# A change to a kernel

A Trainium2 kernel in raw Bass. Each change is traced through the code before it is run; then its result is given, and at the end why.

## The kernel

This version passes the check below. Parts that the changes do not touch are left out, as marked.

~~~python
from collections import namedtuple
from contextlib import ExitStack
import concourse.bass as bass
from concourse import mybir
F32 = mybir.dt.float32
F32R = mybir.dt.float32r
BF16 = mybir.dt.bfloat16
U32 = mybir.dt.uint32
ALU = mybir.AluOpType
ACT = mybir.ActivationFunctionType
AX = mybir.AxisListType
P = 128
H, DH, WIN = 16, 8, 64
HALF = DH // 2
STRIP = 64
# ... lines 16 to 21 left out
PW = 2 * P
NX = 4
NU = PW // P * H // 4
NEG = -1e30
NE, NGR, TOPG, TOPK = 32, 8, 4, 4
# ... lines 27 to 32 left out
def constants(N, T):
    import numpy as np
    cap = max(1, int(N / NE * TOPK * 1.25))
    p = np.arange(P)
    theta = (1.0 / np.float32(10000.0) ** (np.arange(HALF, dtype=np.float32) / np.float32(HALF))).astype(np.float32)
    dim = p // H
    freq = (np.arange(T).astype(np.float32)[None, :] * theta[dim % HALF][:, None]).astype(np.float32)
    sign = np.where(dim < HALF, -1.0, 1.0)[:, None]
    kb = np.arange(P)[None, :]
    head_rows = np.zeros((P, NG), np.float32)
    for s in range(NS):
        for part in range(2):
            head_rows[STRIP * s + part * NG:STRIP * s + (part + 1) * NG] = np.eye(NG)
    fields = {
        "ident": np.eye(P),
        "before": (p[:, None] < p[None, :]),
        "maskq": np.where((kb > p[:, None] % WIN) & (kb <= p[:, None] % WIN + WIN), 0.0, NEG),
        "eye2": (kb % WIN == p[:, None] % WIN),
        "head_rows": head_rows,
        "zero": np.zeros((P, 1)),
        "pen": np.where(p % STRIP == PEN_ROW, NEG, 0.0)[:, None],
        "numbers": np.tile(np.arange(NE), (P, 1)),
        "first": np.tile(np.arange(NE) * (cap // P), (P, 1)),
        "limit": np.tile((np.arange(NE) + 1) * cap, (P, 1)),
        "pair": ((p[:, None, None] * (N // P) + np.arange(N // P)[None, :, None]) * TOPK + np.arange(TOPK)).reshape(P, -1),
        "cos": np.cos(freq),
        "sin": np.sin(freq) * sign,
    }
    at, where = 0, {}
    for name, a in fields.items():
        where[name] = (at, a.shape[1])
        at += a.shape[1]
    return np.concatenate([np.asarray(a, np.float32) for a in fields.values()], 1), where, cap
def block_kernel(nc, x, w_qkv, w_out, group_c, expert_c, bias, w_g, w_u, w_d, s_g, s_u, s_d, const, out, where, cap):
    BT, T, D = x.shape
    N = BT * T
    NT = N // P
    NP = N // PW
    NSLOT = NE * cap
    ST = cap // P
    ROW = D + 2
    OOB = float(1 << 20)
    QK_SCALE = float(DH) ** -0.5
    CH = cap // 2
    TAB = where["cos"][0]
    NM = N // 512
    DRAIN = 3
    EARLY = 6
    NR = 16
    CSTEPS = 2
    GROUPS = ((0, 2), (2, 4), (4, 12), (12, 20), (20, 28), (28, 32))
    def group_of(n):
# ... lines 85 to 93 stand in the diff
    slots_d = nc.dram_tensor("expert_slots", [NSLOT, ROW], F32, kind="Internal").ap()
    pairs_d = nc.dram_tensor("pair_results", [N * TOPK, D], F32, kind="Internal").ap()
    q_d = nc.dram_tensor("rotated_queries", [NP, NPART, DH, NS, NG * PW], BF16, kind="Internal").ap()
    k_d = nc.dram_tensor("rotated_keys", [NP, NPART, DH, NS, NG * (WIN + PW)], BF16, kind="Internal").ap()
    slots_v = slots_d.rearrange("(e p j) c -> e p (j c)", p=P, j=ST)
    pairs_v = pairs_d.rearrange("(p t k) d -> t p (k d)", p=P, k=TOPK)
    with ExitStack() as ctx:
        def sb(name, shape, dt=F32, stack=None):
            return (stack or ctx).enter_context(nc.sbuf_tensor(name, shape, dt))
        def sem(name):
            return ctx.enter_context(nc.semaphore(name))
        bank_pairs = [ctx.enter_context(nc.psum_tensor(f"banks{i}", [P, 2, 512], F32)) for i in range(4)]
        bank = [bank_pairs[i // 2][:, i % 2] for i in range(8)]
        x_all = sb("x_all", [P, NT, D])
# ... lines 108 to 110 left out
        def field(name):
            at, n = where[name]
            return cst[:, at:at + n]
        ident = field("ident")
        numbers = field("numbers")
        pair = field("pair")
        wqkv = sb("wqkv", [P, 3 * D])
        wp = sb("wp", [P, 2, D])
        wsw = sb("wsw", [P, 2, D])
        wout = sb("wout", [P, D])
        ident_b = sb("ident_b", [P, P], BF16)
        before_b = sb("before_b", [P, P], BF16)
        ones_b = sb("ones_b", [P, P], BF16)
# ... lines 124 to 126 left out
        mT = sb("mT", [P, PW], BF16)
        cent = sb("cent", [NGR + NE, D])
        cent_sq = sb("cent_sq", [NGR + NE, D])
# ... lines 130 to 145 left out
        xn = sb("xn", [P, 2, D])
        ta = sb("ta", [P, 2, PW])
        tb = sb("tb", [P, 2, PW])
        rr = sb("rr", [P, 2, PW])
        r1 = sb("r1", [P, 2, PW])
        parts = sb("parts", [P, 2, 3, 2, WIN + PW], BF16)
# ... lines 152 to 156 left out
        on = sb("on", [P, 2, D])
        oT = sb("oT", [P, PW])
        xfe = sb("xfe", [P, NB, 2, TOPK, ROW])
# ... lines 160 to 163 left out
        gi8 = sb("gi8", [P, 2, 8], U32)
# ... lines 165 to 168 left out
        ei8 = sb("ei8", [P, 2, 8], U32)
        ed4 = sb("ed4", [P, 2, TOPK])
        ex4 = sb("ex4", [P, 2, TOPK])
        exs = sb("exs", [P, 2])
        exr = sb("exr", [P, 2])
        oh = sb("oh", [P, 2, TOPK, NE])
        oh2 = sb("oh2", [P, 2, 2, NE])
        sum2 = sb("sum2", [P, NE])
        marks = sb("marks", [P, 2, 3, NE], BF16)
        over = sb("over", [P, 2, NE])
        place = sb("place", [P, 2, NE])
        ohp = sb("ohp", [P, 2, TOPK, NE])
        sidx = sb("sidx", [P, NB, 2, TOPK], U32)
        sgw = sb("sgw", [P, FF])
        suw = sb("suw", [P, FF])
# ... lines 184 to 190 stand in the diff
        yidx = sb("yidx", [P, 2, ST], U32)
        with ExitStack() as attention_only:
            qS = sb("qS", [P, NX, NG, PW], BF16, attention_only)
            kS = sb("kS", [P, NX, NG, WIN + PW], BF16, attention_only)
            pt = sb("pt", [P, NU, 512], F32, attention_only)
            vals = sb("vals", [P, 2, 2, 2, H, 32], F32, attention_only)
        wgu_parts = sb("wgu_parts", [P, 2, 2, 2, FF], F32R)
        xgT_parts = sb("xgT_parts", [P, 2, 2, cap], F32R)
        hact = sb("hact", [P, 2, 2, cap])
        sact = sb("sact", [P, 2, 2, 512])
        yout = sb("yout", [P, 2, ST, D])
        rload = sb("rload", [P, NR, TOPK, D])
        results = [rload[:, 2 * c:2 * c + 2] for c in range(NR // 2)]
        names = """const_loaded tab_loaded x_first x_next x_loaded wqkv_loaded attn_w_loaded w_loaded cent_loaded fill_done zero_done
        zeroed cent_sum cent_len cent_unit centT_done centT_evac casts pick_cast fills swapped strip_fill strip_pen key_lead
        st1_done mv1_done ve1_ready n_pow off1_ready xn_ready xnT_done xnT_evac proj_done rope_c rope_s rope_sum split_hi split_rest split_mid split_lo
        qk_written v_done v_evac v_prev vals_zero p1_scores p1_reduced negm mT_done mT_evac
        p2_scores exp_done pv_done pv_evac pvT_done recip onorm oT_done oT_evac wout_done x1_ready ln2 powers_set w_pow off2_ready unit_ready xf_ready xf_copied
        xfT_done xfT_evac router_done sc_ready route gate_exp gate_done marks_added sel_ready acc_ready pos_done
        pos_read slots slot_ready sh_gu sh_act sh_mul sh_down sh_added
        xgT_done xgT_hi xgT_lo wgu_hi wgu_lo gu_done h_act h_mul down_done y_evac ypair_ready yidx_ready half_sum comb_step stored""".split()
        S = namedtuple("Semaphores", names)(*[sem(n) for n in names])
        strips = [sem(f"strips{b}") for b in range(NX)]
        filled = [sem(f"filled{b}") for b in range(len(FILL_ROWS) - 1)]
        dispatched = [sem(f"dispatched{b}") for b in range(NB)]
        wgu_arrived = [sem(f"wgu_arrived{b}") for b in range(2)]
        wdn_arrived = [sem(f"wdn_arrived{b}") for b in range(2)]
        xg_arrived = [sem(f"xg_arrived{b}") for b in range(2)]
        y_sent = [sem(f"y_sent{b}") for b in range(2)]
        r_arrived = [sem(f"r_arrived{b}") for b in range(NR // 2)]
        def wait(eng, s, value):
            if not (isinstance(value, int) and value < 1):
                eng.wait_ge(s, value)
        def hold(eng):
            eng.nop(nofuse=True)
        def attention_steps(step):
            for tau in range(-1, NP + 6):
                step(*[tau - k if 0 <= tau - k < NP else None for k in (-1, 0, 2, 3, 4, 5, 6)])
        def lagged_steps(eng, step, count, ahead):
            FIRST = 3
            LAST = FIRST + (count - 1 - FIRST) // 2 * 2
            lags = range(-1 if ahead else 0, 2)
            def straight(n):
                step(*[tile_of((n - k) // 2, (n - k) % 2) if 0 <= n - k < count else None for k in lags])
            for n in range(-1 if ahead else 0, FIRST):
                straight(n)
            with eng.Fori(0, (LAST - FIRST) // 2) as i:
                for c in range(2):
                    step(*[tile_of(i + (FIRST + c - k) // 2, (FIRST + c - k) % 2) for k in lags])
            for n in range(LAST, count + 1):
                straight(n)
        block = ctx.enter_context(nc.Block())
        @block.sync
        def _(sp):
            sp.dma_start(x_all[:, 0:4, :], x_v[:, 0:4, :]).then_inc(S.x_first, 16)
            sp.dma_start(cst[:, :], const[:, 0:TAB]).then_inc(S.const_loaded, 16)
            sp.dma_start(x_all[:, 4:12, :], x_v[:, 4:12, :]).then_inc(S.x_next, 16)
            sp.dma_start(tabs[:, :, :], const[:, TAB:TAB + 2 * T].rearrange("p (w t) -> p w t", w=2))\
              .then_inc(S.tab_loaded, 16)
            sp.wait_ge(S.wqkv_loaded, 16)
            sp.dma_start(x_all[:, 12:NT, :], x_v[:, 12:NT, :]).then_inc(S.x_loaded, 16)
            def load_wgu(e, c):
                sp.dma_start(wgu[:, c, 0], w_g[e]).then_inc(wgu_arrived[c], 16)
                sp.dma_start(wgu[:, c, 1], w_u[e]).then_inc(wgu_arrived[c], 16)
            def load_wdn(e, c):
# ... lines 256 to 273 stand in the diff
                        sp.wait_ge(S.key_lead, m + 1)
                    rows = to[m, first:first + step * (count - 1) + 1:step].rearrange("n d s (g t) -> (d s g) n t", g=NG)
# ... lines 276 to 282 stand in the diff
                write_part(m, 0)
                sp.wait_ge(S.split_mid, m + 1)
                write_part(m, 1)
                sp.wait_ge(S.split_lo, m + 1)
                write_part(m, 2)
                wait(sp, S.p2_scores, NU * (m - NX + 1))
                sp.wait_ge(S.qk_written, 16 * 6 * (m + 1))
                if m == 0:
                    sp.wait_ge(S.strip_pen, 1)
                for strip, given in ((qS, q_d), (kS, k_d)):
# ... lines 293 to 302 stand in the diff
                    sp.dma_start(sdw[:, :, :], s_d.rearrange("(c p) n -> p c n", c=2)).then_inc(S.w_loaded, 16)
# ... lines 304 to 311 stand in the diff
                load_slots(e, e)
            def reload(e, c):
                sp.wait_ge(S.xgT_done, 2 * (e - 1))
                sp.wait_ge(S.ypair_ready, e - 1)
                load_slots(e, c)
                sp.wait_ge(S.wgu_lo, e - 1)
                load_wgu(e, c)
            def reload_down(e, c):
                sp.wait_ge(S.down_done, e - 1)
                load_wdn(e, c)
            reload(2, 0)
            with sp.Fori(0, (NE - 4) // 2) as i:
# ... lines 324 to 329 left out
            for b in range(2):
                sp.wait_ge(y_sent[b], 16 * ST * (NE // 2))
            sp.wait_ge(S.zeroed, 16 * NZERO)
            pairs_in = pairs_d.rearrange("(p t k) d -> p t (k d)", p=P, k=TOPK)
            def load_results(q):
                c = q % (NR // 2)
                sp.dma_start(results[c].rearrange("p t k d -> p (t k d)"),
# ... lines 337 to 339 left out
            for q in range(NR // 2, NT // 2):
                sp.wait_ge(S.comb_step, CSTEPS * (q - NR // 2 + 1))
                load_results(q)
        @block.gpsimd
        def _(pool):
            g = nc.gpsimd
            g.memset(mhalf[:, :], -0.5).then_inc(S.cent_len, 1)
# ... lines 347 to 355 stand in the diff
                pool.wait_ge(S.ve1_ready, group + 1)
                pool.wait_ge(S.cent_len, 1)
                g.tensor_tensor(pn[:, first:last], ve1[:, first:last], mhalf[:, 0:last - first], ALU.pow).then_inc(S.n_pow, 1)
            first_power(0)
            first_power(1)
            pool.wait_ge(S.cent_sum, 1)
            g.tensor_scalar(cent_n[:, 1:2], cent_n[:, 0:1], 1e-24, None, ALU.max).then_inc(S.cent_len, 1)
# ... lines 363 to 365 left out
            g.memset(zero[:, :], 0.0).then_inc(S.zero_done, 1)
# ... lines 367 to 370 left out
            def step(n, f, p, s, w, r, z):
                y = z - 1 if z is not None and 0 < z and z - 1 + 4 < NP else None
# ... lines 373 to 385 left out
                def marked():
# ... lines 387 to 390 left out
                    g.tensor_tensor(oh2[:, :, :, :], oh[:, :, 0:2], oh[:, :, 2:TOPK], ALU.add).then_inc(S.marks_added, 1)
                    pool.wait_ge(S.marks_added, 2 * r + 1)
                    m = marks[:, r % 2]
                    g.tensor_tensor(m[:, 1:3], oh2[:, :, 0], oh2[:, :, 1], ALU.add).then_inc(S.sel_ready, 1)
                    pool.wait_ge(S.sel_ready, r + 1)
                    wait(pool, S.acc_ready, r)
                    g.tensor_tensor(sum2[:, :], m[:, 1], m[:, 2], ALU.add).then_inc(S.marks_added, 1)
                    pool.wait_ge(S.marks_added, 2 * r + 2)
                    g.tensor_tensor(marks[:, 1 - r % 2, 0], m[:, 0], sum2[:, :], ALU.add).then_inc(S.acc_ready, 1)
                def ready(m):
                    if m < len(FILL_ROWS) - 1:
                        pool.wait_ge(filled[m], 16 * NFILL)
                    pool.wait_ge(S.xf_copied, m + 1)
                    pool.wait_ge(S.xf_ready, 2 * m + 2)
                    pool.wait_ge(S.gate_done, 2 * m + 2)
                    pool.wait_ge(S.slot_ready, m + 1)
                    hold(pool)
                def behind(signal, value):
                    pool.wait_ge(signal, value)
                    hold(pool)
                def lengths_raised():
# ... lines 412 to 417 left out
                if p is None and z is not None:
# ... lines 419 to 427 left out
                    elif w is not None:
# ... lines 429 to 435 left out
                    elif r is not None:
# ... lines 437 to 480 left out
            pool.wait_ge(S.zeroed, 16 * NZERO)
            def scatter(e, c, more):
                pool.wait_ge(S.yidx_ready, e + 1)
                for j in range(ST):
                    if j == 3 and more:
                        pool.wait_ge(S.h_mul, 4 * e + 8)
                    pool.wait_ge(S.y_evac, ST * e + (j + 1))
# ... lines 488 to 498 left out
        def _(act):
            a = nc.scalar
            act.dma_start(wqkv[:, :], w_qkv).then_inc(S.wqkv_loaded, 16)
            act.dma_start(cent[0:NGR, :], group_c).then_inc(S.cent_loaded, 16)
            act.dma_start(cent[NGR:NGR + NE, :], expert_c).then_inc(S.cent_loaded, 16)
            act.dma_start(wout[:, :], w_out).then_inc(S.attn_w_loaded, 16)
            act.dma_start(bias_b[:, :], bias.rearrange("(o e) -> o e", o=1).broadcast_to([P, NE]))\
               .then_inc(S.attn_w_loaded, 16)
            act.wait_ge(S.cent_loaded, 32)
            a.activation(cent_sq[:, :], cent[:, :], ACT.Square, accum_out=cent_n[:, 0:1]).then_inc(S.cent_sum, 1)
            act.wait_ge(S.const_loaded, 16)
            a.copy(vals[:, :, :, :, :, :].rearrange("p x j b h c -> p (x j b h c)"),
                   field("zero").broadcast_to([P, 2 * 2 * 2 * H * 32])).then_inc(S.vals_zero, 1)
            def shared_silu(m, halves=(0, 1)):
                for h in halves:
                    act.wait_ge(S.sh_gu, 4 * m + (2 * h + 1))
                    wait(act, S.sh_down, m - 1)
                    a.activation(sact[:, m % 2, h], bank[h][:, :], ACT.Silu).then_inc(S.sh_act, 1)
            def step(n, f, p, s, w, r, z):
# ... lines 518 to 529 left out
                def turned_out():
                    act.wait_ge(S.xfT_done, r + 1)
                    a.copy(xfT_all[:, r * PW:(r + 1) * PW], bank[5][:, 0:PW]).then_inc(S.xfT_evac, 1)
# ... lines 533 to 537 left out
                if f is not None:
                    act.wait_ge(S.xnT_done, f + 1)
                    a.copy(xT_all[:, WIN + f * PW:WIN + (f + 1) * PW], bank[5][:, 0:PW]).then_inc(S.xnT_evac, 1)
# ... lines 541 to 547 left out
                if r is not None:
                    act.wait_ge(S.off2_ready, r + 1)
                    wait(act, dispatched[r % NB], 16 * 2 * TOPK * (r // NB))
# ... lines 551 to 565 left out
                if w is not None:
                    act.wait_ge(S.oT_done, w + 1)
                    a.copy(oT[:, :], bank[7][:, 0:PW]).then_inc(S.oT_evac, 1)
                if w == NP - 1:
                    shared_silu(0, (1,))
                if f is not None:
                    lead = parts[:, f % 2, :, 1, 0:WIN]
                    wait(act, S.qk_written, 16 * 6 * (f - 1))
                    if f % NX:
                        act.wait_ge(S.split_lo, f)
                        a.copy(lead, parts[:, 1 - f % 2, :, 1, PW:]).then_inc(S.key_lead, 1)
                    else:
                        a.copy(lead, field("zero").unsqueeze(2).broadcast_to([P, 3, WIN])).then_inc(S.key_lead, 1)
# ... lines 579 to 611 left out
                if f == 1:
                    a.copy(pick[:, :, :], field("head_rows").unsqueeze(2).broadcast_to([P, NG, P])).then_inc(S.pick_cast, 1)
                exponentials(1, 1)
                if p is not None:
                    act.wait_ge(S.mT_done, p + 1)
                    wait(act, S.p2_scores, NU * p)
                    a.copy(mT[:, :], bank[7][:, :].bitcast(BF16)[:, 0:PW]).then_inc(S.mT_evac, 1)
# ... lines 619 to 621 left out
            def expert_step(en, e, ed):
                def silu(ch):
                    for h in range(2):
                        act.wait_ge(S.gu_done, 8 * e.n + (4 * ch + 2 * h + 1))
                        a.activation(hact[:, e.b, h, ch * CH:(ch + 1) * CH], bank[2 + h][:, 0:CH], ACT.Silu)\
                         .then_inc(S.h_act, 1)
                if en is not None:
                    act.wait_ge(wgu_arrived[en.b], 32 * (en.half + 1))
                    wait(act, S.gu_done, 8 * (en.n - 1))
                    a.copy(wgu_parts[:, en.b, 0], wgu[:, en.b]).then_inc(S.wgu_hi, 1)
                if e is not None:
                    wait(act, S.down_done, e.n - 1)
                    silu(0)
                if ed is not None:
                    act.wait_ge(S.down_done, ed.n + 1)
                    wait(act, y_sent[ed.b], 16 * ST * ed.half)
                    act.wait_ge(S.ypair_ready, ed.n + 1)
                    hold(act)
                    for j in range(ST):
                        a.activation(yout[:, ed.b, j], bank[6 + j // 4][:, j % 4 * D:(j % 4 + 1) * D], ACT.Copy,
                                     scale=ypair[:, ed.b, j, 1:2]).then_inc(S.y_evac, 1)
# ... lines 643 to 652 left out
        def _(pe):
            mm = nc.tensor.matmul
            pe.wait_ge(S.const_loaded, 16)
            pe.wait_ge(S.wqkv_loaded, 16)
            def shared_gate_up(m, halves=(0, 1)):
# ... lines 658 to 662 left out
                for h in halves:
                    cols = slice(h * P, (h + 1) * P)
                    wait(pe, S.sh_act, 2 * m + (h - 1) if m else 0)
                    mm(bank[h][:, :], sgw[:, cols], xfT_all[:, m * 512:(m + 1) * 512], start=True, stop=True).then_inc(S.sh_gu, 1)
                    wait(pe, S.sh_mul, 2 * m + (h - 1) if m else 0)
                    mm(bank[2 + h][:, :], suw[:, cols], xfT_all[:, m * 512:(m + 1) * 512], start=True, stop=True)\
                      .then_inc(S.sh_gu, 1)
            def shared_down(m):
                pe.wait_ge(S.sh_mul, 2 * m + 2)
                if m == 0:
                    pe.wait_ge(S.onorm, NP)
                if m == 1:
                    pe.wait_ge(S.x1_ready, NP)
                wait(pe, S.sh_added, m - 1)
# ... lines 677 to 680 left out
                last.then_inc(S.sh_down, 1)
            def step(n, f, p, s, w, r, z):
                def first_scores(j, c):
# ... lines 684 to 692 left out
                    for st in range(NS):
                        rows = slice(STRIP * st, STRIP * (st + 1))
# ... lines 695 to 698 left out
                    for i in range(4):
                        for st in range(NS):
                            rows = slice(STRIP * st, STRIP * (st + 1))
# ... lines 702 to 709 left out
                def second_scores(j, c):
                    u = NU * s + 4 * j + NS * c
                    if u == 0:
                        pe.wait_ge(S.pick_cast, 1)
                        pe.wait_ge(S.fills, 3)
                        pe.wait_ge(S.attn_w_loaded, 16 * 2)
# ... lines 716 to 718 left out
                    for st in range(NS):
                        rows = slice(STRIP * st, STRIP * (st + 1))
# ... lines 721 to 723 left out
                    for i in range(4):
                        for st in range(NS):
                            rows = slice(STRIP * st, STRIP * (st + 1))
                            mm(bank[2 + st][:, i * P:(i + 1) * P], pick[rows, 4 * c + i, :], mT[rows, j * P:(j + 1) * P],
                               start=False, stop=False, skip_group_check=True)
                    for i in range(4):
                        for hb in range(2):
                            for st in range(NS):
                                rows = slice(STRIP * st, STRIP * (st + 1))
# ... lines 733 to 772 left out
                def projection():
                    if z is not None:
                        pe.wait_ge(S.pos_read, z + 1)
# ... lines 776 to 814 left out
                if w is not None:
                    pe.wait_ge(S.pv_evac, 2 * w + 2)
                    pe.wait_ge(S.mT_evac, min(w + 2, NP))
# ... lines 818 to 823 left out
                if z is not None:
                    pe.wait_ge(S.sel_ready, z + 1)
                    wait(pe, S.acc_ready, z)
                    pe.wait_ge(S.v_evac, 3 * min(z + 4, NP))
# ... lines 828 to 863 left out
                if w is not None:
                    pe.wait_ge(S.oT_evac, w + 1)
                    for j in range(2):
                        last = mm(bank[7][:, PW + j * D:PW + (j + 1) * D], oT[:, j * P:(j + 1) * P], wout[:, :],
                                  start=True, stop=True)
                    last.then_inc(S.wout_done, 1)
                if w == NP - 1:
                    shared_gate_up(1, (0,))
                elif r is not None:
                    tokens_turned()
                if r == NP - 1:
# ... lines 875 to 877 left out
                if p is not None:
                    if f is not None:
                        pe.wait_ge(S.rope_c, f + 1)
                    if z is not None:
                        pe.wait_ge(S.pos_read, z + 1)
                    wait(pe, S.v_evac, 3 * p)
                    for j in range(2):
                        at = WIN + p * PW + j * P
                        last = mm(bank[4][:, j * D:(j + 1) * D], xT_all[:, at:at + P], wqkv[:, 2 * D:3 * D],
# ... lines 887 to 890 left out
                if r is not None and w != NP - 1:
                    routed()
                if r == NP - 1:
# ... lines 894 to 900 left out
                    if w is not None:
                        pe.wait_ge(S.x1_ready, w + 1)
                    for j in range(2):
                        last = nc.tensor.transpose(bank[7][:, :].bitcast(BF16)[:, j * P:(j + 1) * P],
                                                   mp[:, j].rearrange("p s c -> p (s c)"), ident_b[:, :])
                    last.then_inc(S.mT_done, 1)
            attention_steps(step)
            for m in range(DRAIN, EARLY):
                shared_gate_up(m)
                shared_down(m - 1)
            shared_down(EARLY - 1)
            pe.wait_ge(S.sh_act, 2 * EARLY)
            pe.wait_ge(S.sh_mul, 2 * EARLY)
            pe.wait_ge(S.sh_added, EARLY)
            pe.wait_ge(S.pos_read, NP)
            pe.wait_ge(S.sc_ready, NP)
            def expert_step(en, e, ed):
                def gate_up(ch):
                    for h in range(2):
                        for w in range(2):
                            wait(pe, (S.h_act, S.h_mul)[w],
                                 4 * e.n + (2 * ch + h - 1) if not isinstance(e.n, int) or e.n else 2 * ch + h - 1)
                            for wp, xp in ((0, 0), (0, 1), (1, 0)):
                                last = mm(bank[2 + 2 * w + h][:, 0:CH],
# ... lines 925 to 927 left out
                            last.then_inc(S.gu_done, 1)
                if en is not None:
                    pe.wait_ge(xg_arrived[en.b], 16 * (en.half + 1))
                    wait(pe, S.xgT_lo, 2 * en.n)
                    for j in range(ST):
                        tt = nc.tensor.transpose(bank[j // 4][:, j % 4 * P:(j % 4 + 1) * P], xg[:, en.b, j, 0:D],
                                                 ident[:, :])
                        if j == 3 or j == ST - 1:
                            tt.then_inc(S.xgT_done, 1)
                if e is not None:
                    pe.wait_ge(S.wgu_hi, e.n + 1)
                    pe.wait_ge(S.wgu_lo, e.n + 1)
                    pe.wait_ge(S.xgT_lo, 2 * e.n + 2)
                    gate_up(0)
                if ed is not None:
                    pe.wait_ge(wdn_arrived[ed.b], 16 * (ed.half + 1))
                    pe.wait_ge(S.h_mul, 4 * ed.n + 4)
                    wait(pe, S.y_evac, ST * ed.n)
                    for j in range(ST):
                        for h in range(2):
                            last = mm(bank[6 + j // 4][:, j % 4 * D:(j % 4 + 1) * D],
                                      hact[:, ed.b, h, j * P:(j + 1) * P], wdn[:, ed.b, h, :],
                                      start=(h == 0), stop=(h == 1))
                    last.then_inc(S.down_done, 1)
# ... lines 952 to 954 left out
            pe.wait_ge(S.h_act, 4 * NE)
            pe.wait_ge(S.h_mul, 4 * NE)
            pe.wait_ge(S.y_evac, ST * NE)
# ... lines 958 to 963 left out
        def _(dve):
            v = nc.vector
            v.memset(ones_b[:, :], 1.0).then_inc(S.casts, 1)
            dve.wait_ge(S.wqkv_loaded, 16)
# ... lines 968 to 982 left out
            def variances(group):
                first, last = GROUPS[group]
                dve.wait_ge(S.mv1_done, last)
                v.tensor_scalar(ve1[:, first:last], mv1[:, first:last, 1], EPS, None, ALU.add).then_inc(S.ve1_ready, 1)
            def offsets(group):
                first, last = GROUPS[group]
# ... lines 989 to 991 left out
            dve.wait_ge(S.x_first, 16)
# ... lines 993 to 997 left out
            def shared_product(m, halves=(0, 1)):
                for h in halves:
                    dve.wait_ge(S.sh_act, 2 * m + (h + 1))
                    dve.wait_ge(S.sh_gu, 4 * m + (2 * h + 2))
                    v.tensor_tensor(sact[:, m % 2, h], sact[:, m % 2, h], bank[2 + h][:, :], ALU.mult).then_inc(S.sh_mul, 1)
            def shared_add(m):
                dve.wait_ge(S.sh_down, m + 1)
                xs = x_all[:, 4 * m:4 * m + 4, :]
                v.tensor_tensor(xs, xs, bank[6 + m % 2][:, :].rearrange("p (t d) -> p t d", d=D), ALU.add)\
                 .then_inc(S.sh_added, 1)
            def step(n, f, p, s, w, r, z):
# ... lines 1009 to 1017 left out
                def minus():
# ... lines 1019 to 1022 left out
                    v.tensor_scalar(minus_part(0), top, -1.0, None, ALU.mult).then_inc(S.negm, 1)
                    dve.wait_ge(S.negm, 2 * p + 1)
                    v.scalar_tensor_tensor(minus_part(1), top, -1.0, minus_part(0), ALU.mult,
                                           ALU.subtract).then_inc(S.negm, 1)
                def rotate():
                    at = f % NX * PW
                    if f == 0:
                        dve.wait_ge(S.x_next, 16)
                    if f == 1:
                        dve.wait_ge(S.x_loaded, 16)
# ... lines 1033 to 1035 left out
                    if f == 0:
                        dve.wait_ge(S.tab_loaded, 16)
                    for q, (t, bk, done) in ((1, (tb, bank[5], S.rope_s)), (0, (ta, bank[4], S.rope_c))):
                        dve.wait_ge(S.proj_done, 2 * f + 2 - q)
                        v.tensor_tensor(t[:, :, :], bk[:, :].rearrange("p (c t) -> p c t", c=2),
                                        tabs[:, q:q + 1, at:at + PW].broadcast_to([P, 2, PW]), ALU.mult).then_inc(done, 1)
# ... lines 1042 to 1046 left out
                    v.tensor_tensor(rr[:, :, :], ta[:, :, :], tb[:, :, :], ALU.add).then_inc(S.rope_sum, 1)
# ... lines 1048 to 1053 left out
                def rest():
                    dve.wait_ge(S.split_hi, f + 1)
                    wait(dve, S.split_mid, f)
                    v.tensor_tensor(r1[:, :, :], rr[:, :, :], parts[:, f % 2, 0, :, WIN:], ALU.subtract).then_inc(S.split_rest, 1)
                def low():
                    dve.wait_ge(S.split_mid, f + 1)
                    wait(dve, S.qk_written, 16 * 6 * (f - 1))
                    v.tensor_tensor(parts[:, f % 2, 2, :, WIN:], r1[:, :, :], parts[:, f % 2, 1, :, WIN:], ALU.subtract).then_inc(S.split_lo, 1)
                def normalise():
# ... lines 1063 to 1067 left out
                    v.tensor_tensor(on[:, :, :].rearrange("p j (h d) -> p j h d", h=H), sums[:, :, :, 0:DH],
                                    rec[:, :, :].unsqueeze(3).broadcast_to([P, 2, H, DH]), ALU.mult).then_inc(S.onorm, 1)
# ... lines 1070 to 1083 left out
                def lengths():
# ... lines 1085 to 1087 left out
                    v.tensor_scalar(pin[:, 0:2], var.unsqueeze(1).broadcast_to([P, 2, 2]), EPS, None, ALU.add).then_inc(S.ln2, 1)
                    v.tensor_scalar(pin[:, 2], var, float(D), 1e-24 * EPS, ALU.mult, ALU.max).then_inc(S.ln2, 1)
                def second_norm():
# ... lines 1091 to 1094 left out
                    v.tensor_tensor(unit[:, :], pout[:, r % 2, 1], pout[:, r % 2, 2], ALU.mult).then_inc(S.unit_ready, 1)
                def scores():
# ... lines 1097 to 1102 left out
                    if r == 0:
                        dve.wait_ge(S.attn_w_loaded, 16 * 2)
                    v.tensor_tensor(es[:, :, :], sc[:, :, NGR:NGR + NE],
                                    bias_b[:, :].unsqueeze(1).broadcast_to([P, 2, NE]), ALU.add).then_inc(S.route, 1)
                def groups():
# ... lines 1108 to 1120 left out
                    v.tensor_reduce(gsel[:, :, :], geq[:, :, :, :], AX.X, ALU.add).then_inc(S.route, 1)
                def masked():
                    dve.wait_ge(S.route, 16 * r + 7)
                    v.tensor_scalar(gpen[:, :, :], gsel[:, :, :], 1e9, -1e9, ALU.mult, ALU.add).then_inc(S.route, 1)
# ... lines 1125 to 1131 left out
                def experts():
# ... lines 1133 to 1141 left out
                    v.tensor_tensor(ed4[:, :, :], em8[:, :, 0:TOPK], em8[:, :, 0:1].broadcast_to([P, 2, TOPK]),
                                    ALU.subtract).then_inc(S.route, 1)
                def mark():
                    dve.wait_ge(S.route, 16 * r + 14)
                    wait(dve, S.acc_ready, r)
# ... lines 1147 to 1149 left out
                def places():
                    dve.wait_ge(S.pos_done, z + 1)
                    both = bank[4][:, 0:2 * NE].rearrange("p (j e) -> p j e", j=2)
                    v.tensor_tensor(over[:, :, :], both, field("limit").unsqueeze(1).broadcast_to([P, 2, NE]), ALU.is_ge)\
                     .then_inc(S.slots, 1)
                    dve.wait_ge(S.slots, 2 * z + 1)
                    v.scalar_tensor_tensor(place[:, :, :], over[:, :, :], OOB, both, ALU.mult, ALU.add)\
                     .then_inc(S.pos_read, 1)
                def chosen():
                    dve.wait_ge(S.pos_read, z + 1)
                    v.tensor_tensor(ohp[:, :, :, :], oh[:, :, :, :],
                                    place[:, :, :].unsqueeze(2).broadcast_to([P, 2, TOPK, NE]), ALU.mult).then_inc(S.slots, 1)
                    dve.wait_ge(S.slots, 2 * z + 2)
                    wait(dve, dispatched[z % NB], 16 * 2 * TOPK * (z // NB))
                    with nc.allow_low_precision("one whole number and zeros"):
                        v.tensor_reduce(sidx[:, z % NB], ohp[:, :, :, :], AX.X, ALU.add).then_inc(S.slot_ready, 1)
                def gates():
# ... lines 1167 to 1169 left out
                    v.tensor_tensor(xfe[:, z % NB, :, :, D + 1], ex4[:, :, :],
                                    exr[:, :].unsqueeze(2).broadcast_to([P, 2, TOPK]), ALU.mult).then_inc(S.gate_done, 1)
# ... lines 1172 to 1205 left out
                if w == NP - 1:
# ... lines 1207 to 1215 left out
                if w == NP - 1:
                    shared_product(1, (0,))
                if r == NP - 1:
                    shared_product(2)
                    shared_add(1)
                if f == 0:
                    dve.wait_ge(S.const_loaded, 16)
                    for copy in (v.tensor_copy(ident_b[:, :], ident),
                                 v.tensor_copy(before_b[:, :], field("before")),
                                 v.tensor_copy(maskq_b[:, :], field("maskq")),
                                 v.tensor_copy(eye2_b[:, :], field("eye2")),
                                 v.tensor_copy(marks[:, 0, 0], field("first"))):
                        copy.then_inc(S.casts, 1)
                    dve.wait_ge(S.cent_len, 3)
                    v.tensor_scalar(cent_sq[:, :], cent[:, :], cent_n[:, 2:3], None, ALU.mult).then_inc(S.cent_unit, 1)
                    dve.wait_ge(S.centT_done, 1)
                    v.tensor_copy(centT[:, :], bank[0][:, 0:NGR + NE]).then_inc(S.centT_evac, 1)
                    dve.wait_ge(S.strip_fill, 2)
                    v.tensor_copy(kS[:, 0, :, 0:WIN], field("pen").unsqueeze(2).broadcast_to([P, NG, WIN])).then_inc(S.strip_pen, 1)
            attention_steps(step)
            for m in range(DRAIN, EARLY):
                shared_product(m)
                shared_add(m - 1)
            shared_add(EARLY - 1)
            def combine(q):
                c = q % (NR // 2)
                dve.wait_ge(r_arrived[c], 16 * (q // (NR // 2) + 1))
                if q == 0:
                    dve.wait_ge(S.sh_added, NM)
                two = results[c]
                v.tensor_tensor(two[:, :, 0:2], two[:, :, 0:2], two[:, :, 2:TOPK], ALU.add).then_inc(S.half_sum, 1)
                xp = x_all[:, 2 * q:2 * q + 2, :]
                for k in range(2):
                    dve.wait_ge(S.half_sum, q + 1)
                    if k:
                        dve.wait_ge(S.comb_step, CSTEPS * q + 1)
                    v.tensor_tensor(xp, xp, two[:, :, k], ALU.add).then_inc(S.comb_step, 1)
            def expert_step(en, e, ed):
                def times_up(ch):
                    for h in range(2):
                        dve.wait_ge(S.h_act, 4 * e.n + (2 * ch + h + 1))
                        dve.wait_ge(S.gu_done, 8 * e.n + (4 * ch + 2 * h + 2))
                        hs = hact[:, e.b, h, ch * CH:(ch + 1) * CH]
                        v.tensor_tensor(hs, hs, bank[4 + h][:, 0:CH], ALU.mult).then_inc(S.h_mul, 1)
                if ed is not None:
                    dve.wait_ge(S.ypair_ready, ed.n + 1)
                    wait(dve, y_sent[ed.b], 16 * ST * ed.half)
                    v.tensor_copy(yidx[:, ed.b], ypair[:, ed.b, :, 0]).then_inc(S.yidx_ready, 1)
                if en is not None:
                    dve.wait_ge(xg_arrived[en.b], 16 * (en.half + 1))
                    wait(dve, S.gu_done, 8 * (en.n - 1))
                    hi, lo = xgT_parts[:, en.b, 0], xgT_parts[:, en.b, 1]
                    halves = ((bank[0], 0, 4 * P), (bank[1], 4 * P, cap))
                    for q, (bk, at, to) in enumerate(halves):
                        dve.wait_ge(S.xgT_done, 2 * en.n + (q + 1))
                        v.tensor_copy(hi[:, at:to], bk[:, 0:to - at]).then_inc(S.xgT_hi, 1)
                    for q, (bk, at, to) in enumerate(halves):
                        dve.wait_ge(S.xgT_hi, 2 * en.n + (q + 1))
                        v.tensor_tensor(lo[:, at:to], bk[:, 0:to - at], hi[:, at:to].bitcast(F32), ALU.subtract)\
                         .then_inc(S.xgT_lo, 1)
                if e is not None:
                    times_up(0)
                if en is not None:
                    dve.wait_ge(S.wgu_hi, en.n + 1)
                    v.tensor_tensor(wgu_parts[:, en.b, 1], wgu[:, en.b], wgu_parts[:, en.b, 0].bitcast(F32),
                                    ALU.subtract).then_inc(S.wgu_lo, 1)
                if e is not None:
                    times_up(1)
                if en is not None:
                    wait(dve, S.yidx_ready, en.n - 1)
                    wait(dve, S.y_evac, ST * (en.n - 1))
                    v.tensor_copy(ypair[:, en.b], xg[:, en.b, :, D:ROW]).then_inc(S.ypair_ready, 1)
            lagged_steps(dve, expert_step, NE, True)
            for m in range(EARLY, NM):
                shared_product(m)
                if m > EARLY:
                    shared_add(m - 1)
            shared_add(NM - 1)
            for q in range(NT // 2):
                combine(q)
_INS = ["L0_attn_x", "L0_attn_Wqkv", "L0_attn_Wout", "L0_ffn_group_centroids", "L0_ffn_expert_centroids",
        "L0_ffn_bias", "L0_ffn_wg", "L0_ffn_wu", "L0_ffn_wd", "L0_ffn_sg", "L0_ffn_su", "L0_ffn_sd"]
def kernel(**inputs):
# ... lines 1299 to 1309 left out
    const, where, cap = constants(shape[0] * shape[1], shape[1])
# ... lines 1311 to 1313 left out
    block_kernel(nc, *args, where, cap)
    r = _run(nc, [arrays], core_ids=[0])
    return r.results[0]["out_0_dram"]
~~~

## The check

Each version is built for the chip and then run in the instruction-level simulator with its race detector on. The run must end, and the outputs must be finite and agree with the reference within bounds. A version can fail by a data race, a semaphore race, a deadlock, NaN or inf, wrong values, a read of memory that it has not written, or a refusal by the build. The simulator fills memory that was never written with NaN and refuses most reads of bytes that still belong to an earlier tile. The race detector takes semaphore waits and drains, with what follows from them, as order. Queue order serves between TensorE's matmuls and transposes, except in the row-tile case below; on another engine it does not order a compute instruction's write after an earlier compute instruction's read, whatever the distance. It also counts as data races, when nothing orders them, two engines on one PSUM bank and 32-partition quadrant, reads included; two matmuls from different row tiles of one tiling mode into one bank and quadrant; and two Pool instructions in which different Q7 cores both read or both write the same 16 partitions, the cores being counted from each operand's start partition. A wait on an engine's compute instruction covers its earlier compute instructions. Most reads of SBUF or PSUM bytes last written under another tensor's name are refused, padding included.

## Change 1, to the kernel above

~~~diff
--- before.py
+++ after.py
@@ -85,9 +85,10 @@
         return [g for g, (first, last) in enumerate(GROUPS) if first <= 2 * n < last][0]
     NB = 3
     NZERO = 8
-    FILL_ROWS = (0, 64, 112, P)
+    FILL_ROWS = (0, 64, P)
     NFILL = 4
-    assert all(n * ST >= PW * k for k, n in enumerate(FILL_ROWS[:3])) and cap <= 3 * PW
+    FIRST_FILLS = 2
+    assert FILL_ROWS[1] * ST >= PW
     assert D == P and cap % P == 0 and NT % 2 == 0 and H * DH == D and T % PW == 0 and T // PW == NX
     x_v = x.rearrange("b (t p) d -> p (b t) d", p=P)
     out_v = out.rearrange("b (t p) d -> p (b t) d", p=P)
@@ -184,7 +185,6 @@
         sdw = sb("sdw", [P, 2, D])
         wgu = sb("wgu", [P, 2, 2, FF])
         wdn = sb("wdn", [P, 2, 2, D])
-        fill = sb("fill", [P, ST, ROW])
         zero = sb("zero", [P, TOPK * D])
         xg = sb("xg", [P, 2, ST, ROW])
         ypair = sb("ypair", [P, 2, ST, 2])
@@ -256,18 +256,17 @@
                 sp.dma_start(wdn[:, c], w_d[e].rearrange("(h p) n -> p h n", p=P)).then_inc(wdn_arrived[c], 16)
             def load_slots(e, c):
                 sp.dma_start(xg[:, c].rearrange("p j c -> p (j c)"), slots_v[e]).then_inc(xg_arrived[c], 16)
-            def zero_pairs():
+            def zero_pairs(i):
                 per = NT // NZERO
-                for i in range(NZERO):
-                    sp.dma_start(pairs_d.rearrange("(p t k) d -> p t (k d)", p=P, k=TOPK)[:, i * per:(i + 1) * per],
-                                 zero[:, :].unsqueeze(1).broadcast_to([P, per, TOPK * D])).then_inc(S.zeroed, 16)
-            def fill_slots(part, first, last):
+                sp.dma_start(pairs_d.rearrange("(p t k) d -> p t (k d)", p=P, k=TOPK)[:, i * per:(i + 1) * per],
+                             zero[:, :].unsqueeze(1).broadcast_to([P, per, TOPK * D])).then_inc(S.zeroed, 16)
+            def fill_slots(piece):
+                part, i = piece // NFILL, piece % NFILL
                 per = NE // NFILL
                 lo, hi = FILL_ROWS[part:part + 2]
-                for i in range(first, last):
-                    sp.dma_start(slots_v[i * per:(i + 1) * per, lo:hi].rearrange("e p c -> p e c"),
-                                 fill[lo:hi, :, :].rearrange("p j c -> p (j c)").unsqueeze(1)
-                                 .broadcast_to([hi - lo, per, ST * ROW])).then_inc(filled[part], 16)
+                rows = slots_v[i * per:(i + 1) * per, lo:hi].rearrange("e (q r) c -> q e (r c)", r=2)
+                sp.dma_start(rows, xg[0:(hi - lo) // 2, :, :, :].rearrange("p r j c -> p (r j c)").unsqueeze(1)
+                             .broadcast_to([(hi - lo) // 2, per, 2 * ST * ROW])).then_inc(filled[part], 16)
             def write_part(m, a):
                 for w, (to, (first, step, count), lead) in enumerate(((q_d, Q_SLOTS[a], WIN), (k_d, K_SLOTS[a], 0))):
                     if w and a == 0:
@@ -276,7 +275,8 @@
                     sp.dma_start(rows, parts[:, m % 2, a, w, lead:].unsqueeze(1)
                                  .broadcast_to([P, count, WIN + PW - lead])).then_inc(S.qk_written, 16)
             sp.wait_ge(S.fill_done, 3)
-            fill_slots(0, 0, 2)
+            for piece in range(FIRST_FILLS):
+                fill_slots(piece)
             sp.wait_ge(S.strip_fill, 2)
             for m in range(NP):
                 sp.wait_ge(S.split_hi, m + 1)
@@ -293,10 +293,12 @@
                     for s in range(NS):
                         sp.dma_start(strip[STRIP * s:STRIP * s + PEN_ROW, m % NX].rearrange("p g t -> p (g t)"),
                                      given[m, :, :, s].rearrange("r d t -> (r d) t")).then_inc(strips[m % NX], 16)
-                if m < 2:
-                    fill_slots(0, 2 + m, 3 + m)
-                elif m < 2 * len(FILL_ROWS) - 2:
-                    fill_slots(m // 2, m % 2 * 2, m % 2 * 2 + 2)
+                if FIRST_FILLS + m < 2 * NFILL:
+                    fill_slots(FIRST_FILLS + m)
+                elif FIRST_FILLS + m < 2 * NFILL + NZERO:
+                    if FIRST_FILLS + m == 2 * NFILL:
+                        sp.wait_ge(S.zero_done, 1)
+                    zero_pairs(FIRST_FILLS + m - 2 * NFILL)
                 if m == NX:
                     sp.dma_start(sgw[:, :], s_g).then_inc(S.w_loaded, 16)
                     sp.dma_start(suw[:, :], s_u).then_inc(S.w_loaded, 16)
@@ -304,8 +306,6 @@
                     for e in range(2):
                         load_wgu(e, e)
                         load_wdn(e, e)
-            sp.wait_ge(S.zero_done, 1)
-            zero_pairs()
             for b in range(NB):
                 sp.wait_ge(dispatched[b], 16 * 2 * TOPK * len(range(b, NP, NB)))
             for e in range(2):
@@ -347,9 +347,9 @@
             g.memset(powers[:, 0], -0.5).then_inc(S.powers_set, 1)
             g.memset(powers[:, 1], 0.5).then_inc(S.powers_set, 1)
             g.memset(powers[:, 2], -0.5).then_inc(S.powers_set, 1)
-            g.memset(fill[:, :, 0:D], 0.0).then_inc(S.fill_done, 1)
-            g.memset(fill[:, :, D:D + 1], OOB).then_inc(S.fill_done, 1)
-            g.memset(fill[:, :, D + 1:ROW], 0.0).then_inc(S.fill_done, 1)
+            g.memset(xg[:, :, :, 0:D], 0.0).then_inc(S.fill_done, 1)
+            g.memset(xg[:, :, :, D:D + 1], OOB).then_inc(S.fill_done, 1)
+            g.memset(xg[:, :, :, D + 1:ROW], 0.0).then_inc(S.fill_done, 1)
             g.memset(qS[:, :, :, :].rearrange("p x g t -> p (x g t)").bitcast(F32), 1.0019378662109375).then_inc(S.strip_fill, 1)
             def first_power(group):
                 first, last = GROUPS[group]
~~~

### Trace

1. The diff, hunk by hunk.
- Hunk 1: `FILL_ROWS` goes from three parts to `(0, 64, P)`; `FIRST_FILLS = 2` is added; the assert shrinks. `filled` becomes two semaphores, and Pool's `ready(m)` waits on them for m = 0, 1.
- Hunk 2: the SBUF tensor `fill` is removed.
- Hunk 3: `zero_pairs(i)` issues one piece on `S.zeroed`; `fill_slots(piece)` reads `xg[0:32]` and writes `slots_v[..., lo:hi]` on `filled[part]`.
- Hunk 4: pieces 0 and 1 are issued after `S.fill_done` reaches 3.
- Hunk 5: in the m loop, pieces 2 to 7 and then the eight `zero_pairs` pieces are issued, with a wait on `S.zero_done`.
- Hunk 6: the wait and `zero_pairs()` after the loop are removed.
- Hunk 7: the three Pool memsets write `xg` in place of `fill`.

2. Sizes. The input shapes are left out. `GROUPS` ends at 32, and `group_of` compares `2 * n` with it, which gives NT = 32, N = 4096, NP = 16. Then cap = int(4096 / 32 · 4 · 1.25) = 640 and ST = 5, which agrees with `halves` splitting at 4·P = 512 and ending at `cap`. ROW = 130. The new assert reads 64·5 = 320 ≥ 256 and holds. SBUF use falls by `fill`, 5·130·4 = 2600 bytes a partition.

3. Shape and coverage of the fill DMA. In `slots_v`, expert e, row p holds slots 5p to 5p+4, 650 elements. With `(q r)`, r = 2, rows lo+2q and lo+2q+1 are adjacent in DRAM, so `(r c)` merges into 1300 contiguous elements. The destination is [32, 8, 1300]. The source `xg[0:32]` gives 2·5·130 = 1300 elements a partition, broadcast over 8 experts; the Trainium skill, "DMA: Bandwidth & Descriptors", allows a source to repeat. Pieces 0 to 3 cover rows 0 to 63 for experts 0–7, 8–15, 16–23, 24–31; pieces 4 to 7 cover rows 64 to 127. Every slot is written once. The pattern has period 130 in both r halves: zeros, OOB at column D, zero at D+1, as before. Each DMA engine gets 2 partitions × 8 runs of 5200 bytes, far below any descriptor limit.

4. Who writes `xg` before the fill reads it? The three memsets cover columns 0:128, 128 and 129 of all partitions and both buffers under the name `xg`, and SP waits `S.fill_done` ≥ 3 before piece 0. The memsets touch disjoint columns, and each starts at partition 0, so each Q7 core keeps its own 16 partitions. Their neighbours write `powers` and `qS`. The read finds written bytes.

5. The m loop by hand. m = 0: piece 2; m = 1: piece 3, so `filled[0]` reaches 64; m = 2 to 5: pieces 4 to 7, so `filled[1]` reaches 64; m = 6: 2+6 = 8, wait `S.zero_done` ≥ 1, `zero_pairs(0)`; m = 13: 15 < 16, `zero_pairs(7)`; m = 14, 15: nothing. `S.zeroed` ends at 128 = 16·NZERO, the value in both `wait_ge(S.zeroed, 16 * NZERO)` lines. Each of these waits asks for the full total, so no mix of increments meets it early. per = 32/8 = 4 tiles, covering all 32.

6. Can the later issue of part 1 form a cycle? `ready(1)` needs piece 7, issued at m = 5; the old code issued part 1 at m = 2, 3, but made `ready(2)` need part 2, issued at m = 4, 5. SP at m = 5 needs `split_lo` ≥ 6 and `p2_scores` ≥ 2·NU. In `attention_steps`, f = 5 falls at tau = 5, s = 1 at tau = 4, and z = 1 at tau = 7. The call sites of `ready` are left out. It waits on `slot_ready` ≥ m+1, produced by `chosen` at z = m, so `ready(1)` cannot stand before tau = 7. Engines producing SP's inputs at tau ≤ 5 need only earlier Pool steps. `zero_done` comes from Pool's memset ahead of `step`. No cycle appears.

7. Fill against dispatch in `slots_d`. Dispatch 0 puts at most 256 tokens in one expert, slots below 256 < 320, rows below 64, ordered by `filled[0]`. Dispatch 1 onward follows `filled[1]` ≥ 64, after which all rows are filled. The old third part is thus absorbed, and both write-after-write pairs are ordered.

8. New hazard: `load_slots` overwrites `xg` while a fill DMA may still read it. The write is `sp.dma_start(xg[:, c]..., slots_v[e])`. Sharing SP's queue does not order these two, which split `xg` over the engines differently (32 partitions against 128): the same skill page states that nothing orders DMAs across the 16 engines. Is there a semaphore chain? Before `load_slots(e, e)` SP executes `sp.wait_ge(dispatched[b], 16 * 2 * TOPK * len(range(b, NP, NB)))` for b = 0, 1, 2, totals 768, 640, 640, covering all 16 dispatches. The dispatch DMAs are in left-out lines. The printed `ready(m)` waits `filled[0]` at m = 0 and `filled[1]` at m = 1, followed by `hold(pool)`, and collects the producers of `xfe` and `sidx`, the dispatch's data, so dispatches from 1 onward issue after both waits. The chain runs: fill complete, `filled` = 64, Pool's wait, dispatch issued, `dispatched` total, SP's wait, `load_slots`. Reads of `xg` and the memsets both precede the overwrite. The same chain orders the read of `slots_v[e]` after its fill.

9. Other users of `xg`. PE's transposes and DVE's `tensor_copy(ypair...)` wait on `xg_arrived`, whose increments are untouched. `load_slots` overwrites all of `xg[:, c]`, so no fill value survives. `xg` is allocated on `ctx` before `attention_only`, so it does not alias `qS`, `kS`, `pt` or `vals`.

10. The moved zeroing. It reads `zero` after the `zero_done` wait, which was moved into the loop rather than dropped. `pairs_d` is next written by Pool's `scatter`, after `pool.wait_ge(S.zeroed, 16 * NZERO)`, and read by `load_results` after SP's own wait. The removed block held no other wait. The neighbouring DMAs on SP write `qS`, `kS`, `q_d`, `k_d` and weights, none of which overlaps `pairs_d`.

11. Weighing. Coverage, counts and values of both fills are preserved, and no cycle was found. The riskiest new access is the overwrite of `xg` by `load_slots` against the fill DMAs' reads; it is closed by `pool.wait_ge(filled[m], 16 * NFILL)` together with SP's waits on `dispatched[b]`. The remaining risks are the left-out call sites of `ready` and the builder's handling of the new rearrange. The version is expected to pass.

Verdict before the run: it passes the check (chance of passing: 88 in 100).

### Result

The version passed the check. It also gave the right result on a Trainium2 chip.

## Why change 1 passed

A near version produced NaN or inf:

~~~text
NonfiniteError: expert_slots has 56160 nan elements, 67.5%
~~~

From that version to this one (the hunks that bear on the fault; 10 others are left out):

~~~diff
--- before.py
+++ after.py
@@ -86,5 +85,9 @@
         return [g for g, (first, last) in enumerate(GROUPS) if first <= 2 * n < last][0]
     NB = 3
-    NZERO = NP
+    NZERO = 8
+    FILL_ROWS = (0, 64, P)
+    NFILL = 4
+    FIRST_FILLS = 2
+    assert FILL_ROWS[1] * ST >= PW
     assert D == P and cap % P == 0 and NT % 2 == 0 and H * DH == D and T % PW == 0 and T // PW == NX
     x_v = x.rearrange("b (t p) d -> p (b t) d", p=P)
@@ -262,4 +261,11 @@
                 sp.dma_start(pairs_d.rearrange("(p t k) d -> p t (k d)", p=P, k=TOPK)[:, i * per:(i + 1) * per],
                              zero[:, :].unsqueeze(1).broadcast_to([P, per, TOPK * D])).then_inc(S.zeroed, 16)
+            def fill_slots(piece):
+                part, i = piece // NFILL, piece % NFILL
+                per = NE // NFILL
+                lo, hi = FILL_ROWS[part:part + 2]
+                rows = slots_v[i * per:(i + 1) * per, lo:hi].rearrange("e (q r) c -> q e (r c)", r=2)
+                sp.dma_start(rows, xg[0:(hi - lo) // 2, :, :, :].rearrange("p r j c -> p (r j c)").unsqueeze(1)
+                             .broadcast_to([(hi - lo) // 2, per, 2 * ST * ROW])).then_inc(filled[part], 16)
             def write_part(m, a):
                 for w, (to, (first, step, count), lead) in enumerate(((q_d, Q_SLOTS[a], WIN), (k_d, K_SLOTS[a], 0))):
@@ -269,4 +275,7 @@
                     sp.dma_start(rows, parts[:, m % 2, a, w, lead:].unsqueeze(1)
                                  .broadcast_to([P, count, WIN + PW - lead])).then_inc(S.qk_written, 16)
+            sp.wait_ge(S.fill_done, 3)
+            for piece in range(FIRST_FILLS):
+                fill_slots(piece)
             sp.wait_ge(S.strip_fill, 2)
             for m in range(NP):
@@ -285,7 +294,10 @@
                         sp.dma_start(strip[STRIP * s:STRIP * s + PEN_ROW, m % NX].rearrange("p g t -> p (g t)"),
                                      given[m, :, :, s].rearrange("r d t -> (r d) t")).then_inc(strips[m % NX], 16)
-                if m == 0:
-                    sp.wait_ge(S.zero_done, 1)
-                zero_pairs(m)
+                if FIRST_FILLS + m < 2 * NFILL:
+                    fill_slots(FIRST_FILLS + m)
+                elif FIRST_FILLS + m < 2 * NFILL + NZERO:
+                    if FIRST_FILLS + m == 2 * NFILL:
+                        sp.wait_ge(S.zero_done, 1)
+                    zero_pairs(FIRST_FILLS + m - 2 * NFILL)
                 if m == NX:
                     sp.dma_start(sgw[:, :], s_g).then_inc(S.w_loaded, 16)
@@ -336,4 +348,7 @@
             g.memset(powers[:, 1], 0.5).then_inc(S.powers_set, 1)
             g.memset(powers[:, 2], -0.5).then_inc(S.powers_set, 1)
+            g.memset(xg[:, :, :, 0:D], 0.0).then_inc(S.fill_done, 1)
+            g.memset(xg[:, :, :, D:D + 1], OOB).then_inc(S.fill_done, 1)
+            g.memset(xg[:, :, :, D + 1:ROW], 0.0).then_inc(S.fill_done, 1)
             g.memset(qS[:, :, :, :].rearrange("p x g t -> p (x g t)").bitcast(F32), 1.0019378662109375).then_inc(S.strip_fill, 1)
             def first_power(group):
@@ -384,4 +399,6 @@
                     g.tensor_tensor(marks[:, 1 - r % 2, 0], m[:, 0], sum2[:, :], ALU.add).then_inc(S.acc_ready, 1)
                 def ready(m):
+                    if m < len(FILL_ROWS) - 1:
+                        pool.wait_ge(filled[m], 16 * NFILL)
                     pool.wait_ge(S.xf_copied, m + 1)
                     pool.wait_ge(S.xf_ready, 2 * m + 2)
~~~

The easiest place to break was the fill of `expert_slots`. `load_slots` reads all of `slots_v[e]`, 640 rows of 130 elements. The dispatches write at most 4096·4 = 16384 of the 20480 slots, so by the code every slot must be written before that load.

The near version had no `fill_slots` and no memsets of `xg`, and the check fills unwritten memory with NaN. The message's 56160 elements are 432 rows of 130, and 67.5% gives 83200 = 640·130, one expert's block with 208 rows dispatched. The message names no instruction; the read is likely `load_slots`. That version on a chip: not run.

Here `FILL_ROWS = (0, 64, P)` with `NFILL = 4` gives eight pieces, two issued before the loop and six at m = 0 to 5, covering all rows of all 32 experts.

The new source `xg` is written before the fill reads it, through `sp.wait_ge(S.fill_done, 3)`. It is overwritten only after `pool.wait_ge(filled[m], 16 * NFILL)` and SP's waits on `dispatched[b]`. That chain rests on full completion counts: the Trainium skill, "DMA: Bandwidth & Descriptors", states that a shared queue does not order two DMAs and only the full completion count does.

The trace in hindsight. Steps 3, 5 and 8 decided it: full coverage by the eight pieces, `filled` reaching 64 twice, and the chain to `load_slots` through totals 768, 640, 640. Step 2 inferred the sizes from `GROUPS`; the near message, 83200 = 640·130, confirms cap and ROW. Steps 6, 7 and 8 rested on left-out lines, the call sites of `ready` and the dispatch DMAs. The pass settles, for the check, both doubts of step 11: those call sites order the accesses without a cycle, and the builder accepts the new rearrange.

To carry over. When the pre-fill of a scattered DRAM buffer is re-cut or given a reused SBUF source, count that the pieces still cover every row that the later whole-block load reads. Then follow a chain of full DMA completion counts from the fill to the first overwrite of that source.
